# A change to a kernel

A Trainium2 kernel in Tile for eight cores. Each change is traced through the code before it is run; then its result is given, and at the end why.

## The inputs

From the reference program:

~~~python
kernel_name = 'mk_recurrent_d1_jaxref_r8_307a46'
~~~

The reference program's inputs, by name, type and shape, before any split over the cores:

~~~text
L0_attn_x: bfloat16 [2, 2048, 128]
L0_attn_cpe1_w: bfloat16 [128, 1, 3]
L0_attn_cpe1_b: bfloat16 [128]
L0_attn_norm1_g: bfloat16 [128]
L0_attn_norm1_b: bfloat16 [128]
L0_attn_in_w: bfloat16 [128, 128]
L0_attn_in_b: bfloat16 [128]
L0_attn_actp_w: bfloat16 [128, 128]
L0_attn_actp_b: bfloat16 [128]
L0_attn_dwc_w: bfloat16 [128, 1, 3]
L0_attn_dwc_b: bfloat16 [128]
L0_attn_qk_w: bfloat16 [128, 256]
L0_attn_qk_b: bfloat16 [256]
L0_attn_lepe_w: bfloat16 [128, 1, 3]
L0_attn_lepe_b: bfloat16 [128]
L0_attn_out_w: bfloat16 [128, 128]
L0_attn_out_b: bfloat16 [128]
L0_attn_cpe2_w: bfloat16 [128, 1, 3]
L0_attn_cpe2_b: bfloat16 [128]
L0_attn_norm2_g: bfloat16 [128]
L0_attn_norm2_b: bfloat16 [128]
L0_attn_fc1_w: bfloat16 [128, 512]
L0_attn_fc1_b: bfloat16 [512]
L0_attn_fc2_w: bfloat16 [512, 128]
L0_attn_fc2_b: bfloat16 [128]
L0_ffn_Wg: bfloat16 [8, 128]
L0_ffn_W1: bfloat16 [8, 256, 128]
L0_ffn_W2: bfloat16 [8, 256, 128]
L0_ffn_W3: bfloat16 [8, 128, 256]
~~~

## The kernel

This version passes the check below.

~~~python
import contextlib
import numpy as np
import ml_dtypes
import concourse.bass as bass
import concourse.tile as tile
from concourse import mybir
from concourse.libnrt import PhysicalAddress, get_dma_mask_from_physical, logical_to_physical_core_id
BF = mybir.dt.bfloat16
F32 = mybir.dt.float32
ACTF = mybir.ActivationFunctionType
OP = mybir.AluOpType
NB = ml_dtypes.bfloat16
C_ID, C_CEN, C_J = 0, 128, 256
KC = 258
C_HM, C_HM2, C_F9, C_E9, C_P0 = 0, 128, 272, 400, 528
KD = 784
def input_shard_spec():
    return {}
def _const_tables():
    t = np.zeros((128, KC), np.float32)
    u = np.zeros((128, KD), np.float32)
    p = np.arange(128)
    t[:, C_ID:C_ID + 128] = np.eye(128)
    t[:, C_CEN:C_CEN + 128] = np.eye(128) - 1.0 / 128
    t[:, C_J] = 1.0 / 128
    same = (p[:, None] // 8) == (p[None, :] // 8)
    u[:, C_HM:C_HM + 128] = same
    u[:, C_HM2:C_HM2 + 128] = same / 2048.0
    u[:, C_HM2 + 128:C_HM2 + 144] = (p[:, None] // 8 == np.arange(16)[None, :]) / 2048.0
    u[p, C_F9 + p % 8] = 1.0
    u[:, C_E9 + 8] = 1.0
    u[0, C_P0:C_P0 + 128] = 1.0
    u[1, C_P0 + 128:C_P0 + 256] = 1.0
    return t.astype(NB), u.astype(NB)
def _ptabs():
    t = np.zeros((8, 72, 144), np.float32)
    w = np.zeros((8, 3, 520), np.float32)
    for me in range(8):
        for r in range(8):
            if r // 4 != me // 4:
                continue
            for i in range(8):
                t[me, r * 9 + i, i:128:8] = 1.0
            t[me, r * 9 + 8, 128:144] = 1.0
        w[me, 0, :] = 1.0
        w[me, 1, 4] = 1.0 if me % 4 == 0 else 0.0
        w[me, 2, 515] = 1.0 if me % 4 == 3 else 0.0
    return t.astype(NB), w.astype(NB)
def _edge():
    t = np.zeros((8, 128, 5), np.float32)
    for me in range(8):
        l, r = me % 4 == 0, me % 4 == 3
        t[me, :, 0] = 0.0 if l else 1.0
        t[me, :, 1] = 0.0 if r else 1.0
        t[me, :, 2:5] = 1e-5
        if l:
            t[me, 0:4, 2] = 1e35
            t[me, 0:3, 3] = 1e35
        if r:
            t[me, 4:8, 2] = 1e35
            t[me, 125:128, 4] = 1e35
    return t
def kernel(tc, ins, outs):
    nc = tc.nc
    A = lambda k: ins["L0_attn_" + k]
    x_in = A("x")[:, :, :].rearrange("b n c -> (b n) c")
    od = outs[0][:, :, :].rearrange("b n c -> (b n) c")
    c1, c2 = _const_tables()
    t72, tind = _ptabs()
    ctab = nc.inline_tensor(c1, name="ctab")
    dtab = nc.inline_tensor(c2, name="dtab")
    ptab = nc.inline_tensor(t72, name="ptab")
    itab = nc.inline_tensor(tind, name="itab")
    btab = nc.inline_tensor(_edge(), name="btab")
    wscr = nc.dram_tensor("wscr", [8, 512], BF)
    with contextlib.ExitStack() as ctx:
        sb = ctx.enter_context(tc.sbuf_pool(name="sb", bufs=1))
        wk = ctx.enter_context(tc.sbuf_pool(name="wk", bufs=10))
        psb = ctx.enter_context(tc.psum_pool(name="psb", bufs=2))
        pex = ctx.enter_context(tc.psum_pool(name="pex", bufs=2))
        pey = ctx.enter_context(tc.psum_pool(name="pey", bufs=2))
        pacc = ctx.enter_context(tc.psum_pool(name="pacc", bufs=1))
        T = lambda name, shape, dt=BF: sb.tile(shape, dt, name=name)
        V, S, P, G, Y = nc.vector, nc.scalar, nc.tensor, nc.gpsimd, nc.sync
        def ring(pool, tag):
            def alloc(dt=F32):
                n = 512 if dt == F32 else 1024
                return pool.tile([128, n], dt, name="ps_" + tag, tag=tag)
            return alloc
        PB, P1, P2 = ring(psb, "b"), ring(pex, "e"), ring(pey, "f")
        turn = [0]
        def PX(dt=F32):
            turn[0] += 1
            return (P1, P2)[turn[0] % 2](dt)
        wall = T("wall", [128, 8, 768])
        all72 = T("all72", [72, 128])
        every = T("every", [128, 7, 2, 256])
        ctx.enter_context(tc.manual_schedule())
        cc = ctx.enter_context(tc.collective(replica_groups=[list(range(8))], shared_outs=[wall[:], all72[:], every[:]], sems=4))
        xa = T("xa", [128, 2, 2, 128])
        xh = T("xh", [128, 128])
        edge = T("edge", [128, 5], F32)
        pt72 = T("pt72", [72, 144])
        ind = T("ind", [128, 520])
        con = T("con", [128, KC])
        con2 = T("con2", [128, KD])
        wdB = T("wdB", [128, 128, 3])
        inw = T("inw", [128, 128])
        actw = T("actw", [128, 128])
        qkw = T("qkw", [128, 256])
        wg = T("wg", [128, 128])
        w1o = T("w1o", [128, 2, 128])
        w2o = T("w2o", [128, 2, 128])
        w3o = T("w3o", [128, 256])
        outw = T("outw", [128, 128])
        f1w = T("f1w", [128, 512])
        f2w = T("f2w", [128, 4, 128])
        fc1c = T("fc1c", [128, 4])
        f1bc = T("f1bc", [128, 4], F32)
        qk2 = T("qk2", [128, 256])
        fin2 = T("fin2", [128, 2, 128])
        finb = T("finb", [128, 2, 128], F32)
        ones = T("ones", [128, 264])
        hl = T("hl", [128, 128])
        wtok = T("wtok", [128, 4, 128])
        names = [("cpe1_w", 3), ("cpe1_b", 1), ("dwc_w", 3), ("dwc_b", 1), ("norm1_g", 1), ("norm1_b", 1), ("in_b", 1),
                 ("lepe_w", 3), ("cpe2_w", 3), ("actp_b", 1), ("lepe_b", 1), ("out_b", 1), ("cpe2_b", 1), ("norm2_g", 1), ("norm2_b", 1)]
        at, o = {}, 0
        for n, w in names:
            at[n] = (o, w)
            o += w
        prm = T("prm", [128, o])
        prf = T("prf", [128, o], F32)
        col16 = lambda n: prm[:, at[n][0]:at[n][0] + 1]
        col = lambda n: prf[:, at[n][0]:at[n][0] + 1]
        tap = lambda n, k: prf[:, at[n][0] + k:at[n][0] + k + 1]
        def lp(eng, n):
            o, w = at[n]
            src = A(n)[:, :, :].rearrange("c o k -> c (o k)") if w == 3 else A(n)[:].rearrange("(c o) -> c o", o=1)
            eng.dma_start(out=prm[:, o:o + w], in_=src)
        zz = T("zz", [128, 128])
        epsb = T("epsb", [128, 1], F32)
        warm = T("warm", [128, 1], F32)
        V.memset(zz[:], 0.0)
        V.memset(wg[:], 0.0)
        V.memset(epsb[:], 1e-5)
        V.memset(xh[:], 0.0)
        pid = Y.partition_id()
        Y.dma_start(out=xa[:], in_=x_in[bass.ds(pid * 512, 512), :].rearrange("(c p j) d -> p c j d", c=2, j=2))
        S.dma_start(out=con[:], in_=ctab[:, :])
        lp(S, "cpe1_w")
        S.dma_start(out=wg[0:8, :], in_=ins["L0_ffn_Wg"][:, :])
        S.activation(out=warm[:], in_=epsb[:], func=ACTF.Sqrt)
        Y.dma_start(out=xh[0:4, :], in_=x_in[bass.ds((pid * 512 + 4092) % 4096, 4), :])
        Y.dma_start(out=xh[4:8, :], in_=x_in[bass.ds((pid * 512 + 512) % 4096, 4), :])
        for n in ("cpe1_b", "norm1_g", "dwc_w", "dwc_b", "norm1_b", "in_b", "out_b", "lepe_w", "cpe2_w", "cpe2_b", "norm2_g"):
            lp(G, n)
        V.memset(ind[:], 0.0)
        V.memset(qk2[:], 0.0)
        V.memset(qk2[0:2, :], 1.0)
        Y.dma_start(out=w1o[:], in_=ins["L0_ffn_W1"][bass.ds(pid, 1), :, :].rearrange("o (p j) d -> p (o j) d", j=2))
        Y.dma_start(out=edge[:], in_=btab[bass.ds(pid, 1), :, :].rearrange("o p k -> (o p) k"))
        Y.dma_start(out=w2o[:], in_=ins["L0_ffn_W2"][bass.ds(pid, 1), :, :].rearrange("o (p j) d -> p (o j) d", j=2))
        Y.dma_start(out=w3o[:], in_=ins["L0_ffn_W3"][bass.ds(pid, 1), :, :].rearrange("o d h -> (o d) h"))
        Y.dma_start(out=wdB[:].rearrange("p c k -> p (c k)"), in_=A("dwc_w")[:, :, :].rearrange("c o k -> (o) (c k)").broadcast_to([128, 384]))
        Y.dma_start(out=inw[:], in_=A("in_w")[:, :])
        Y.dma_start(out=ind[0:3, :], in_=itab[bass.ds(pid, 1), :, :].rearrange("o p k -> (o p) k"))
        Y.dma_start(out=qkw[:], in_=A("qk_w")[:, :])
        Y.dma_start(out=qk2[0:1, :], in_=A("qk_b")[None, :])
        Y.dma_start(out=con2[:], in_=dtab[:, :])
        Y.dma_start(out=actw[:], in_=A("actp_w")[:, :])
        Y.dma_start(out=pt72[:], in_=ptab[bass.ds(pid, 1), :, :].rearrange("o p k -> (o p) k"))
        lp(Y, "actp_b")
        lp(Y, "lepe_b")
        ident = con[:, C_ID:C_ID + 128]
        cen = con[:, C_CEN:C_CEN + 128]
        half = T("half", [128, 8], F32)
        m1 = T("m1", [128, 1], F32)
        mv = T("mv", [128, 5, 2], F32)
        V.memset(half[:], -0.5)
        V.memset(m1[:], -1.0)
        eps6 = T("eps6", [128, 1], F32)
        V.memset(eps6[:], 1e-6)
        V.memset(mv[:, 4, :], 1.0)
        V.memset(ones[:], 1.0)
        V.memset(hl[:], 0.0)
        V.memset(wtok[:], 0.0)
        pfs = [pacc.tile([128, 512], F32, name=f"pf{c}") for c in range(2)]
        pfc = [p[:, 0:256] for p in pfs]
        def keep(k):
            for _ in range(k):
                P.matmul(pfc[0][:, 0:128], lhsT=zz[:], rhs=zz[:], start=True, stop=True, skip_group_check=True)
        def diag(D, base, n):
            for k in range(3):
                G.tensor_scalar(out=D[k][:], in0=base, scalar1=tap(n, k), scalar2=1.0, op0=OP.mult, op1=OP.mult)
        D1c, D1, DL, D2c, D2 = ([T(f"{n}{k}", [128, 128]) for k in range(3)] for n in ("D1c", "D1", "DL", "D2c", "D2"))
        keep(30)
        oB = at["lepe_w"][0]
        cx = at["cpe2_w"][0] + 1
        V.tensor_copy(out=prf[:, 0:3:2], in_=prm[:, 0:3:2])
        V.tensor_scalar(out=prf[:, 1:2], in0=prm[:, 1:2], scalar1=1.0, scalar2=None, op0=OP.add)
        for k in range(3):
            V.tensor_scalar(out=D1c[k][:], in0=cen, scalar1=tap("cpe1_w", k), scalar2=None, op0=OP.mult)
            S.activation(out=D1[k][:], in_=ident, func=ACTF.Identity, scale=tap("cpe1_w", k))
        st = T("st", [128, 5, 6], F32)
        for cj in range(4):
            V.bn_stats(out=st[:, cj, :], in_=xa[:, cj // 2, cj % 2, :])
        pxr = PX(BF)
        for cj in range(4):
            P.transpose(pxr[:, cj * 128:(cj + 1) * 128], xa[:, cj // 2, cj % 2, :], ident)
        xr = T("xr", [128, 520])
        S.copy(out=xr[:, 0:256], in_=pxr[:, 0:256])
        pgt = PB(BF)
        P.transpose(pgt[:, 0:128], wg[:], ident)
        P.transpose(pgt[:, 128:256], xh[:], ident)
        S.copy(out=xr[:, 256:512], in_=pxr[:, 256:512])
        wgT = T("wgT", [128, 8])
        S.copy(out=wgT[:], in_=pgt[:, 0:8])
        S.copy(out=xr[:, 512:520], in_=pgt[:, 128:136])
        keep(3)
        pca, pcb = PB(), PB()
        P.matmul(pca[:, 0:256], lhsT=cen, rhs=xr[:, 0:256], start=True, stop=True)
        P.matmul(pcb[:, 0:264], lhsT=cen, rhs=xr[:, 256:520], start=True, stop=True)
        pb = PX()
        P.matmul(pb[:, 8:16], lhsT=cen, rhs=wgT[:], start=True, stop=True)
        P.matmul(pb[:, 0:1], lhsT=cen, rhs=col16("cpe1_b"), start=True, stop=True)
        for cj in range(4):
            V.bn_aggr(out=mv[:, cj, :], in_=st[:, cj, :])
        V.bn_stats(out=st[0:8, 4, :], in_=xh[0:8, :])
        sd = T("sd", [128, 5], F32)
        S.activation(out=sd[:, 0:4], in_=mv[:, 0:4, 1], func=ACTF.Sqrt, bias=epsb[:])
        V.bn_aggr(out=mv[0:8, 4, :], in_=st[0:8, 4, :])
        rsb = T("rsb", [128, 5])
        rs0 = T("rs0", [128, 4], F32)
        xc = T("xc", [128, 520])
        S.copy(out=xc[:, 0:256], in_=pca[:, 0:256])
        with nc.allow_low_precision("scale"):
            V.reciprocal(out=rsb[:, 0:4], in_=sd[:, 0:4])
        S.activation(out=sd[:, 4:5], in_=mv[:, 4:5, 1], func=ACTF.Sqrt, bias=edge[:, 2:3])
        S.copy(out=xc[:, 256:520], in_=pcb[:, 0:264])
        bb = T("bb", [128, 16], F32)
        wgc = T("wgc", [128, 16])
        V.tensor_copy(out=wgc[:, 0:8], in_=pb[:, 8:16])
        V.tensor_copy(out=bb[:, 0:1], in_=pb[:, 0:1])
        V.reciprocal(out=rs0[:], in_=sd[:, 0:4])
        V.tensor_tensor(out=wgc[:, 8:16], in0=pb[:, 8:16], in1=wgc[:, 0:8], op=OP.subtract)
        hf = T("hf", [128, 5], F32)
        V.tensor_scalar(out=hf[:], in0=prm[:, 4:9], scalar1=0.5, scalar2=None, op0=OP.mult)
        keep(4)
        psa, psc = PB(), pfs[1]
        for j in range(2):
            P.matmul(psa[:, 128 * j:128 * j + 128], lhsT=rsb[:, j:j + 1].broadcast_to([128, 128]), rhs=ident, start=True, stop=True)
        for j in range(2):
            P.matmul(psc[:, 128 * j:128 * j + 128], lhsT=rsb[:, 2 + j:3 + j].broadcast_to([128, 128]), rhs=ident, start=True, stop=True)
        with nc.allow_low_precision("scale"):
            V.reciprocal(out=rsb[:, 4:5], in_=sd[:, 4:5])
        P.matmul(psc[:, 256:264], lhsT=rsb[:, 4:5].broadcast_to([128, 128]), rhs=ident[:, 0:8], start=True, stop=True)
        pg = PX()
        for cj in range(4):
            P.matmul(pg[:, cj * 16:cj * 16 + 16], lhsT=xr[:, cj * 128:cj * 128 + 128], rhs=wgc[:], start=True, stop=True)
        xn = T("xn", [128, 520])
        xnv = [xn[:, 4 + 256 * c:260 + 256 * c].rearrange("q (p j) -> q j p", j=2) for c in range(2)]
        v3 = lambda a: a.rearrange("q (j p) -> q j p", j=2)
        V.tensor_tensor(out=xnv[0], in0=v3(xc[:, 0:256]), in1=v3(psa[:, 0:256]), op=OP.mult)
        c1x, c1r = v3(xc[:, 256:512]), v3(psc[:, 0:256])
        V.tensor_tensor(out=xnv[1][:, :, 0:4], in0=c1x[:, :, 0:4], in1=c1r[:, :, 0:4], op=OP.mult)
        for o, c in ((0, 0), (4, 516)):
            V.tensor_tensor(out=xn[:, c:c + 4], in0=xc[:, 512 + o:516 + o], in1=psc[:, 256 + o:260 + o], op=OP.mult)
        V.tensor_tensor(out=xnv[1][:, :, 4:128], in0=c1x[:, :, 4:128], in1=c1r[:, :, 4:128], op=OP.mult)
        lg2 = T("lg2", [128, 4, 16], F32)
        wsum = T("wsum", [128, 1], F32)
        V.tensor_copy(out=lg2[:].rearrange("p a b -> p (a b)"), in_=pg[:, 0:64])
        V.reduce_sum(out=wsum[:], in_=hf[:, 0:3], axis=mybir.AxisListType.X)
        inwk = [T(f"inwk{k}", [128, 128]) for k in range(3)]
        inwg = T("inwg", [128, 128])
        wmine = T("wmine", [128, 768])
        pw12 = PX(BF)
        for j in range(2):
            P.transpose(pw12[:, j * 128:(j + 1) * 128], w1o[:, j, :], ident)
        for j in range(2):
            P.transpose(pw12[:, 256 + j * 128:384 + j * 128], w2o[:, j, :], ident)
        S.copy(out=wmine[:, 0:512], in_=pw12[:, 0:512])
        ch1 = [(1, 262), (263, 256)]
        ycs = T("ycs", [128, 520])
        sq = T("sq", [128, 520])
        py1 = []
        def conv1(ci):
            c0, n = ch1[ci]
            py = PB()
            py1.append(py)
            for k in range(3):
                P.matmul(py[:, 0:n], lhsT=D1c[k][:], rhs=xn[:, c0 - 1 + k:c0 - 1 + k + n], start=(k == 0), stop=(k == 2))
            S.activation(out=sq[:, c0:c0 + n], in_=py[:, 0:n], func=ACTF.Square, bias=bb[:, 0:1])
        conv1(0)
        pbi = PX()
        P.matmul(pbi[:, 0:1], lhsT=inw[:], rhs=col16("norm1_b"), start=True, stop=True)
        V.tensor_tensor(out=bb[:, 1:2], in0=pbi[:, 0:1], in1=col16("in_b"), op=OP.add)
        pw3 = PX(BF)
        w3v = w3o[:].rearrange("d (p j) -> d j p", j=2)
        for j in range(2):
            P.transpose(pw3[:, j * 128:(j + 1) * 128], w3v[:, j, :], ident)
        V.tensor_copy(out=wmine[:, 512:768], in_=pw3[:, 0:256])
        cc.remote_dma_broadcast_einops(wall[:], wmine[:], remote_sem=cc.sems[0], repeat="R p f -> S p R f")
        cc.wait_inc(cc.sems[0], 16, acquire=[wall[:]])
        conv1(1)
        S.activation(out=inwg[:], in_=inw[:], func=ACTF.Identity, scale=hf[:, 4:5])
        lg = T("lg", [128, 4, 8], F32)
        srt = T("srt", [128, 4, 8], F32)
        s12 = T("s12", [128, 4], F32)
        dl = T("dl", [128, 4, 8], F32)
        msk = T("msk", [128, 4, 8], F32)
        th = T("th", [128, 4, 8], F32)
        G.tensor_scalar(out=hl[:, 0:1], in0=bb[:, 1:2], scalar1=wsum[:], scalar2=hf[:, 3:4], op0=OP.mult, op1=OP.add)
        G.tensor_scalar(out=hl[:, 1:3], in0=hf[:, 0:3:2], scalar1=bb[:, 1:2], scalar2=-1.0, op0=OP.mult, op1=OP.mult)
        for k in range(3):
            G.tensor_tensor(out=inwk[k][:], in0=inwg[:], in1=wdB[:, :, k], op=OP.mult)
        G.tensor_tensor(out=lg[:], in0=lg2[:, :, 0:8], in1=lg2[:, :, 8:16], op=OP.add)
        G.tensor_tensor(out=lg[:], in0=lg[:], in1=rs0[:].unsqueeze(2).broadcast_to([128, 4, 8]), op=OP.mult)
        G.tensor_copy(out=prf[:, oB:oB + 6], in_=prm[:, oB:oB + 6])
        G.tensor_copy(out=prf[:, 3:11], in_=prm[:, 3:11])
        diag(DL, ident, "lepe_w")
        G.tensor_scalar(out=prf[:, cx:cx + 1], in0=prf[:, cx:cx + 1], scalar1=1.0, scalar2=1.0, op0=OP.add, op1=OP.mult)
        actg = T("actg", [128, 128])
        xn1 = T("xn1", [128, 520])
        xi = T("xi", [128, 520])
        act = T("act", [128, 520])
        def var_cols(sqt, pc):
            pv = PX()
            for i, (c, a, b) in enumerate(pc):
                P.matmul(pv[:, i:i + 1], lhsT=sqt[:, c:c + 128], rhs=con[:, C_J:C_J + 1], start=True, stop=True)
            return pv
        def spread(rr, pc, alloc):
            pB = alloc()
            o = 0
            for i, (c, a, b) in enumerate(pc):
                P.matmul(pB[:, o:o + b - a], lhsT=rr[:, i:i + 1].broadcast_to([128, 128]), rhs=ident[:, a:b], start=True, stop=True)
                o += b - a
            return pB, o
        pcs = [[(1, 0, 128), (126, 3, 128), (135, 119, 128)], [(263, 0, 125), (388, 0, 3), (391, 0, 128)]]
        sds = [T(f"sd1{ci}", [128, 3], F32) for ci in range(2)]
        rrs = [T(f"rr1{ci}", [128, 3]) for ci in range(2)]
        def ln1_sd(ci):
            pv = var_cols(sq, pcs[ci])
            S.activation(out=sds[ci][:], in_=pv[:, 0:3], func=ACTF.Sqrt, bias=edge[:, 3 + ci:4 + ci])
        def ln1_y(ci):
            c0, n = ch1[ci]
            V.tensor_scalar(out=ycs[:, c0:c0 + n], in0=py1[ci][:, 0:n], scalar1=bb[:, 0:1], scalar2=None, op0=OP.add)
        def ln1_rr(ci):
            with nc.allow_low_precision("scale"):
                V.reciprocal(out=rrs[ci][:], in_=sds[ci][:])
        pBs = []
        def ln1_mul(ci):
            c0, n = ch1[ci]
            V.tensor_tensor(out=xn1[:, c0:c0 + n], in0=ycs[:, c0:c0 + n], in1=pBs[ci][:, 0:n], op=OP.mult)
        ch3 = [(3, 258), (261, 256)]
        lep = T("lep", [128, 520])
        sho = T("sho", [128, 520])
        def conv(D, src, ci, p):
            c0, n = ch3[ci]
            for k in range(3):
                P.matmul(p[:, 0:n], lhsT=D[k][:], rhs=src[:, c0 - 1 + k:c0 - 1 + k + n], start=(k == 0), stop=(k == 2))
        def conv_out(p, dst, ci, bias):
            c0, n = ch3[ci]
            S.activation(out=dst[:, c0:c0 + n], in_=p[:, 0:n], func=ACTF.Identity, bias=bias)
        conv(D1, xn, 0, pfs[1])
        ln1_sd(0)
        ln1_y(0)
        keep(2)
        ln1_sd(1)
        psh = PB()
        conv(D1, xn, 1, psh)
        ln1_rr(0)
        S.activation(out=warm[:], in_=epsb[:], func=ACTF.Tanh)
        pBs.append(spread(rrs[0], pcs[0], PX)[0])
        pr6 = PX(BF)
        P.transpose(pr6[:, 0:128], hl[:], ident)
        ln1_y(1)
        ln1_mul(0)
        V.tensor_tensor(out=bb[:, 11:12], in0=col16("cpe1_b"), in1=col16("out_b"), op=OP.add)
        ln1_rr(1)
        xib = T("xib", [128, 128])
        conv_out(pfs[1], sho, 0, bb[:, 11:12])
        keep(3)
        pBs.append(spread(rrs[1], pcs[1], PX)[0])
        xiv = xi[:, 4:516].rearrange("q (c p j) -> q c j p", c=2, j=2)
        kt = T("kt", [128, 4, 128])
        vt = T("vt", [128, 4, 128])
        chx = [(2, 260), (262, 256)]
        pxs = []
        thx = []
        def xi_mm(ci):
            c0, n = chx[ci]
            px = PX()
            P.matmul(px[:, 0:n], lhsT=xib[:], rhs=ind[:, c0:c0 + n], start=True, stop=False)
            for k in range(3):
                P.matmul(px[:, 0:n], lhsT=inwk[k][:], rhs=xn1[:, c0 - 1 + k:c0 - 1 + k + n], start=False, stop=(k == 2))
            pxs.append(px)
            t = wk.tile([128, 264], BF, name="thx")
            thx.append(t)
            S.activation(out=t[:, 0:n], in_=px[:, 0:n], func=ACTF.Tanh)
        def xi_mul(ci):
            c0, n = chx[ci]
            V.scalar_tensor_tensor(out=xi[:, c0:c0 + n], in0=thx[ci][:, 0:n], scalar=1.0, in1=pxs[ci][:, 0:n], op0=OP.add, op1=OP.mult)
            c = 2 if ci == 0 else 516
            G.tensor_scalar(out=xi[:, c:c + 2], in0=xi[:, c:c + 2], scalar1=edge[:, ci:ci + 1], scalar2=1.0, op0=OP.mult, op1=OP.mult)
        V.tensor_copy(out=xib[:], in_=pr6[:, 0:128])
        xi_mm(0)
        conv_out(psh, sho, 1, bb[:, 11:12])
        ln1_mul(1)
        for cj in range(4):
            V.max(out=srt[:, cj, :], in_=lg[:, cj, :])
        V.tensor_tensor(out=s12[:], in0=srt[:, :, 0], in1=srt[:, :, 1], op=OP.add)
        V.tensor_tensor(out=msk[:], in0=lg[:], in1=srt[:, :, 1:2].broadcast_to([128, 4, 8]), op=OP.is_ge)
        V.scalar_tensor_tensor(out=dl[:], in0=s12[:].unsqueeze(2).broadcast_to([128, 4, 8]), scalar=-0.5, in1=lg[:], op0=OP.mult, op1=OP.add)
        S.activation(out=th[:], in_=dl[:], func=ACTF.Tanh)
        keep(4)
        xi_mm(1)
        V.scalar_tensor_tensor(out=wtok[:, :, 0:8], in0=th[:], scalar=1.0, in1=msk[:], op0=OP.add, op1=OP.mult)
        xi_mul(0)
        pw = PX(BF)
        for cj in range(4):
            P.transpose(pw[:, cj * 128:(cj + 1) * 128], wtok[:, cj, :], ident)
        wT = T("wT", [128, 512])
        xi_mul(1)
        S.mul(out=wT[:].rearrange("e (c p j) -> e c j p", c=2, j=2), in_=pw[:, 0:512].rearrange("e (c j p) -> e c j p", c=2, j=2), mul=0.25)
        for c in (3, 516):
            G.tensor_scalar(out=sho[:, c:c + 1], in0=sho[:, c:c + 1], scalar1=edge[:, c // 516:c // 516 + 1], scalar2=1.0, op0=OP.mult, op1=OP.mult)
        diag(D2c, cen, "cpe2_w")
        G.tensor_scalar(out=actg[:], in0=actw[:], scalar1=col("norm1_g"), scalar2=1.0, op0=OP.mult, op1=OP.mult)
        Y.dma_start(out=wscr[:, :], in_=wT[0:8, :])
        wB = T("wB", [128, 8, 512])
        for h in range(1, 4):
            Y.dma_start(out=wB[:, 2 * h:2 * h + 2, :].rearrange("p e t -> p (e t)"), in_=wscr[2 * h:2 * h + 2, :].rearrange("e (o t) -> o (e t)", o=1).broadcast_to([128, 1024]))
        lp(Y, "norm2_b")
        Y.dma_start(out=outw[:], in_=A("out_w")[:, :])
        Y.dma_start(out=f1w[:], in_=A("fc1_w")[:, :])
        Y.dma_start(out=fc1c[:], in_=A("fc1_b")[:].rearrange("(k p) -> p k", p=128))
        Y.dma_start(out=f2w[:], in_=A("fc2_w")[:, :].rearrange("(k p) d -> p k d", p=128))
        Y.dma_start(out=fin2[:, 0, :], in_=A("cpe2_b")[None, :].broadcast_to([128, 128]))
        Y.dma_start(out=fin2[:, 1, :], in_=A("fc2_b")[None, :].broadcast_to([128, 128]))
        pks = []
        ek = T("ek", [128, 512])
        ktf = kt[:].rearrange("p a b -> p (a b)")
        vtf = vt[:].rearrange("p a b -> p (a b)")
        def k_mm(c):
            pk = PX()
            for j in range(2):
                o = j * 128
                P.matmul(pk[:, o:o + 128], lhsT=xiv[:, c, j, :], rhs=qkw[:, 128:256], start=True, stop=False)
                P.matmul(pk[:, o:o + 128], lhsT=ones[:, 0:128], rhs=qk2[:, 128:256], start=False, stop=True)
            pks.append(pk)
            S.activation(out=ek[:, 256 * c:256 * c + 256], in_=pk[:, 0:256], func=ACTF.Exp, bias=m1[:])
        def k_out(c):
            V.scalar_tensor_tensor(out=ktf[:, 256 * c:256 * c + 256], in0=ek[:, 256 * c:256 * c + 256], scalar=1.0, in1=pks[c][:, 0:256], op0=OP.min, op1=OP.max)
        pvt = PB(BF)
        def v_tr(c):
            for j in range(2):
                P.transpose(pvt[:, (2 * c + j) * 128:(2 * c + j + 1) * 128], xiv[:, c, j, :], ident)
        k_mm(0)
        v_tr(0)
        k_mm(1)
        v_tr(1)
        k_out(0)
        V.tensor_copy(out=vtf[:], in_=pvt[:, 0:512])
        k_out(1)
        xo = xn[:, 4:516]
        xws = [T(f"xw{e}", [128, 512]) for e in range(8)]
        def xw_p(e):
            p = P2()
            P.matmul(p[:], lhsT=con2[:, C_P0 + 128 * e:C_P0 + 128 * e + 128], rhs=wT[:], start=True, stop=True)
            V.tensor_tensor(out=xws[e][:], in0=xo, in1=p[:], op=OP.mult)
        q = T("q", [128, 520])
        def q_mm(ci, pq):
            c0, n = ch3[ci]
            P.matmul(pq[:, 0:n], lhsT=qkw[:, 0:128], rhs=xi[:, c0:c0 + n], start=True, stop=False)
            P.matmul(pq[:, 0:n], lhsT=qk2[:, 0:128], rhs=ones[:, 0:n], start=False, stop=True)
            eq = wk.tile([128, 264], BF, name="eq")
            S.activation(out=eq[:, 0:n], in_=pq[:, 0:n], func=ACTF.Exp, bias=m1[:])
            return lambda: V.scalar_tensor_tensor(out=q[:, c0:c0 + n], in0=eq[:, 0:n], scalar=1.0, in1=pq[:, 0:n], op0=OP.min, op1=OP.max)
        ggs = {}
        s1s = {}
        def p1(i):
            e, j = i // 2, i % 2
            p = P1()
            P.matmul(p[:], lhsT=wall[:, e, j * 128:(j + 1) * 128], rhs=xo, start=True, stop=True)
            s1s[i] = wk.tile([128, 512], BF, name="s1")
            S.activation(out=s1s[i][:], in_=p[:], func=ACTF.Silu)
        q0 = q_mm(0, PB())
        q1 = q_mm(1, pfs[1])
        pkv = P1()
        pc9 = pfs[0][:, 256:384]
        pls = [PB()]
        conv(DL, xi, 0, pls[0])
        for cj in range(4):
            P.matmul(pkv[:, 0:128], lhsT=vt[:, cj, :], rhs=kt[:, cj, :], start=(cj == 0), stop=(cj == 3))
        for cj in range(4):
            P.matmul(pc9, lhsT=con2[:, C_E9:C_E9 + 128], rhs=kt[:, cj, :], start=(cj == 0), stop=False, skip_group_check=True)
        kvm = T("kvm", [128, 128])
        q0()
        V.tensor_tensor(out=kvm[:], in0=pkv[:, 0:128], in1=con2[:, C_HM:C_HM + 128], op=OP.mult)
        p1(0)
        P.matmul(pc9, lhsT=con2[:, C_F9:C_F9 + 128], rhs=kvm[:], start=False, stop=True, skip_group_check=True)
        mine9 = T("mine9", [9, 128])
        V.tensor_copy(out=mine9[:], in_=pfs[0][0:9, 256:384])
        cc.remote_dma_broadcast_einops(all72[:], mine9[:], remote_sem=cc.sems[1], repeat="R p f -> S (R p) f")
        cc.wait_inc(cc.sems[1], 16, acquire=[all72[:]])
        p1(1)
        xw_p(0)
        pls.append(PB())
        conv(DL, xi, 1, pls[1])
        xw_p(1)
        q1()
        V.tensor_copy(out=prf[:, oB + 6:oB + 11], in_=prm[:, oB + 6:oB + 11])
        pb2 = pfs[1]
        P.matmul(pb2[:, 0:1], lhsT=actw[:], rhs=col16("norm1_b"), start=True, stop=True)
        P.matmul(pb2[:, 1:2], lhsT=cen, rhs=col16("cpe2_b"), start=True, stop=True)
        V.tensor_tensor(out=bb[:, 2:3], in0=pb2[:, 0:1], in1=col("actp_b"), op=OP.add)
        V.tensor_copy(out=bb[:, 3:4], in_=pb2[:, 1:2])
        def xw(e, eng):
            eng.tensor_tensor(out=xws[e][:], in0=xo, in1=wB[:, e, :], op=OP.mult)
        def p2(i):
            e, j = i // 2, i % 2
            p = P2()
            P.matmul(p[:], lhsT=wall[:, e, 256 + j * 128:384 + j * 128], rhs=xws[e][:], start=True, stop=True)
            ggs[i] = wk.tile([128, 512], BF, name="gg")
            V.tensor_tensor(out=ggs[i][:], in0=s1s.pop(i)[:], in1=p[:], op=OP.mult)
        def pf_mm(i, cs=(0, 1)):
            e, j = i // 2, i % 2
            gv = ggs[i][:].rearrange("q (c p j) -> q c j p", c=2, j=2)
            for c, t in [(c, t) for c in cs for t in range(2)]:
                P.matmul(pfc[c][:, t * 128:t * 128 + 128], lhsT=gv[:, c, t, :], rhs=wall[:, e, 512 + j * 128:640 + j * 128],
                         start=(i == 0 and t == 0), stop=(i == 15), skip_group_check=True)
        LA = 3
        def step(i):
            p2(i)
            if i > 1:
                pf_mm(i - 2)
            if i + LA < 16:
                p1(i + LA)
        kvb = T("kvb", [128, 144])
        a3 = T("a3", [128, 520])
        x2 = T("x2", [128, 520])
        qz = T("qz", [128, 520])
        xcs = T("xcs", [128, 512])
        sq2 = T("sq2", [128, 512])
        xn2 = T("xn2", [128, 512])
        hT = T("hT", [128, 2, 2, 2, 256])
        pcd = [[(3, 0), (131, 0), (133, 126)], [(261, 0), (389, 0)]]
        def act_mm(ci):
            c0, n = ch3[ci]
            pa = PB()
            P.matmul(pa[:, 0:n], lhsT=actg[:], rhs=xn1[:, c0:c0 + n], start=True, stop=True)
            S.activation(out=act[:, c0:c0 + n], in_=pa[:, 0:n], func=ACTF.Silu, bias=bb[:, 2:3])
        rze = T("rze", [128, 5, 128])
        def den():
            pd = PB()
            for i, (c, a) in enumerate(pcd[0] + pcd[1]):
                P.matmul(pd[:, 16 * i:16 * i + 16], lhsT=q[:, c:c + 128], rhs=kvb[:, 128:144], start=True, stop=True)
            dn = T("dn", [128, 80], F32)
            S.activation(out=dn[:], in_=pd[:, 0:80], func=ACTF.Identity, bias=eps6[:])
            rz = T("rz", [128, 80])
            with nc.allow_low_precision("scale"):
                V.reciprocal(out=rz[:], in_=dn[:])
            S.copy(out=rze[:].rearrange("p m (h d) -> p (m h) d", d=8), in_=rz[:].unsqueeze(2).broadcast_to([128, 80, 8]))
        def scale_q(ci):
            c0, n = ch3[ci]
            pz = PB()
            o = 0
            for i, (c, a) in enumerate(pcd[ci]):
                P.matmul(pz[:, o:o + 128 - a], lhsT=rze[:, 3 * ci + i, :], rhs=ident[:, a:128], start=True, stop=True)
                o += 128 - a
            V.tensor_tensor(out=qz[:, c0:c0 + n], in0=q[:, c0:c0 + n], in1=pz[:, 0:n], op=OP.mult)
        def lepe_attn(ci):
            c0, n = ch3[ci]
            pl = PB()
            P.matmul(pl[:, 0:n], lhsT=ident, rhs=lep[:, c0:c0 + n], start=True, stop=False)
            P.matmul(pl[:, 0:n], lhsT=kvb[:, 0:128], rhs=qz[:, c0:c0 + n], start=False, stop=True)
            V.tensor_tensor(out=a3[:, c0:c0 + n], in0=act[:, c0:c0 + n], in1=pl[:, 0:n], op=OP.mult)
        def out_proj(ci):
            c0, n = ch3[ci]
            p = PB()
            P.matmul(p[:, 0:n], lhsT=outw[:], rhs=a3[:, c0:c0 + n], start=True, stop=True)
            V.tensor_tensor(out=x2[:, c0:c0 + n], in0=sho[:, c0:c0 + n], in1=p[:, 0:n], op=OP.add)
        def conv2(c):
            py = PB()
            for k in range(3):
                P.matmul(py[:, 0:256], lhsT=D2c[k][:], rhs=x2[:, 3 + 256 * c + k:3 + 256 * c + k + 256], start=(k == 0), stop=(k == 2))
            S.activation(out=sq2[:, 256 * c:256 * c + 256], in_=py[:, 0:256], func=ACTF.Square, bias=bb[:, 3:4])
            S.activation(out=xcs[:, 256 * c:256 * c + 256], in_=py[:, 0:256], func=ACTF.Identity, bias=bb[:, 3:4])
        rr2 = {}
        pc2 = [[(256 * c, 0, 128), (256 * c + 128, 0, 128)] for c in range(2)]
        def ln2a(c):
            pv = PB()
            for i in range(2):
                P.matmul(pv[:, i:i + 1], lhsT=sq2[:, 256 * c + 128 * i:256 * c + 128 * i + 128], rhs=con[:, C_J:C_J + 1], start=True, stop=True)
            vv = T(f"vv{c}", [128, 2], F32)
            V.tensor_scalar(out=vv[:], in0=pv[:, 0:2], scalar1=1e-5, scalar2=None, op0=OP.add)
            rr2[c] = T(f"rr2{c}", [128, 2])
            G.tensor_tensor(out=rr2[c][:], in0=vv[:], in1=half[:, 0:2], op=OP.pow)
        def ln2b(c):
            pB, o = spread(rr2[c], pc2[c], PB)
            V.tensor_tensor(out=xn2[:, 256 * c:256 * c + 256], in0=xcs[:, 256 * c:256 * c + 256], in1=pB[:, 0:256], op=OP.mult)
        f1g = T("f1g", [128, 512])
        phs = {}
        psos = []
        def f1bias():
            p = PB()
            for k in range(4):
                P.matmul(p[:, k:k + 1], lhsT=f1w[:, k * 128:(k + 1) * 128], rhs=col16("norm2_b"), start=True, stop=True)
            V.tensor_tensor(out=f1bc[:], in0=p[:, 0:4], in1=fc1c[:], op=OP.add)
        def fc1(c, h, alloc):
            ph = alloc()
            phs[c, h] = ph
            for i in range(2):
                k = 2 * h + i
                P.matmul(ph[:, 256 * i:256 * i + 256], lhsT=f1g[:, k * 128:(k + 1) * 128], rhs=xn2[:, 256 * c:256 * c + 256], start=True, stop=True)
        def gelu(c, h):
            for i in range(2):
                k = 2 * h + i
                S.activation(out=hT[:, c, h, i, :], in_=phs[c, h][:, 256 * i:256 * i + 256], func=ACTF.Gelu, bias=f1bc[:, k:k + 1])
        tg = T("tg", [128, 512])
        so = T("so", [128, 512])
        ob = T("ob", [128, 512])
        def s_pre(c):
            if not psos:
                psos.append(P1())
            pso = psos[0][:, 256 * c:256 * c + 256]
            for j in range(2):
                o = pso[:, j * 128:(j + 1) * 128]
                for k in range(3):
                    b0 = 3 + 256 * c + k
                    P.matmul(o, lhsT=x2[:, b0:b0 + 256].rearrange("q (p j) -> q j p", j=2)[:, j, :], rhs=D2[k][:], start=(c == 0 and j == 0 and k == 0), stop=False, skip_group_check=True)
        def s_post(c):
            pso = psos[0][:, 256 * c:256 * c + 256]
            for k in range(4):
                for j in range(2):
                    P.matmul(pso[:, j * 128:(j + 1) * 128], lhsT=hT[:, c, k // 2, k % 2, :].rearrange("q (p j) -> q j p", j=2)[:, j, :], rhs=f2w[:, k, :],
                             start=False, stop=(k == 3), skip_group_check=True)
        def s_out(c):
            V.tensor_tensor(out=so[:, 256 * c:256 * c + 256], in0=finb[:].rearrange("p j d -> p (j d)"), in1=psos[0][:, 256 * c:256 * c + 256], op=OP.add)
        def fin(c):
            h = slice(256 * c, 256 * c + 256)
            S.activation(out=tg[:, h], in_=pfc[c], func=ACTF.Silu, scale=2.0)
            tmp = wk.tile([128, 256], BF, name="tmp")
            V.tensor_tensor(out=tmp[:], in0=tg[:, h], in1=so[:, h], op=OP.mult)
            V.tensor_tensor(out=ob[:, h], in0=tmp[:], in1=xa[:, c, :, :].rearrange("p j d -> p (j d)"), op=OP.add)
        xw(2, G)
        xw(3, G)
        p1(2)
        conv_out(pls[0], lep, 0, col("lepe_b"))
        conv_out(pls[1], lep, 1, col("lepe_b"))
        step(0)
        act_mm(0)
        act_mm(1)
        for c in (3, 516):
            G.tensor_scalar(out=act[:, c:c + 1], in0=act[:, c:c + 1], scalar1=edge[:, c // 516:c // 516 + 1], scalar2=1.0, op0=OP.mult, op1=OP.mult)
        for e in range(4, 8):
            xw(e, G)
        for j in range(2):
            G.tensor_tensor(out=finb[:, j, :], in0=fin2[:, 0, :], in1=fin2[:, 1, :], op=OP.add)
        step(1)
        pe = PB()
        P.matmul(pe[:, 0:144], lhsT=all72[:], rhs=pt72[:], start=True, stop=True)
        V.tensor_tensor(out=kvb[:], in0=pe[:, 0:144], in1=con2[:, C_HM2:C_HM2 + 144], op=OP.mult)
        step(2)
        den()
        step(3)
        scale_q(0)
        scale_q(1)
        step(4)
        lepe_attn(0)
        lepe_attn(1)
        step(5)
        out_proj(0)
        out_proj(1)
        step(6)
        f1bias()
        step(7)
        conv2(0)
        conv2(1)
        G.tensor_scalar(out=f1g[:], in0=f1w[:], scalar1=col("norm2_g"), scalar2=1.0, op0=OP.mult, op1=OP.mult)
        step(8)
        ln2a(0)
        ln2a(1)
        diag(D2, ident, "cpe2_w")
        step(9)
        step(10)
        ln2b(0)
        ln2b(1)
        step(11)
        fc1(0, 0, PB)
        step(12)
        fc1(0, 1, PB)
        s_pre(0)
        step(13)
        fc1(1, 0, P1)
        gelu(0, 0)
        gelu(0, 1)
        s_pre(1)
        step(14)
        fc1(1, 1, PB)
        step(15)
        gelu(1, 0)
        gelu(1, 1)
        s_post(0)
        s_post(1)
        s_out(0)
        s_out(1)
        pf_mm(14, (0,))
        pf_mm(15, (0,))
        pf_mm(14, (1,))
        pf_mm(15, (1,))
        for c in range(2):
            fin(c)
            Y.dma_start(out=od[256 * c:256 * c + 256, :].rearrange("(p j) d -> p j d", j=2),
                        in_=ob[:, 256 * c:256 * c + 256].rearrange("p (j d) -> p j d", j=2))
            for arm in tc.SwitchCoreId([mybir.EngineType.Pool, mybir.EngineType.SP], n=128):
                r = arm.logical % 8
                base = arm.logical - r
                phys = [logical_to_physical_core_id(base + i, arm.node_id_4) for i in range(8)]
                if r:
                    to = PhysicalAddress.from_phys(phys[0], node_id=arm.node_id_4)
                    cc.remote_dma(every[:, r - 1, c, :], ob[:, 256 * c:256 * c + 256], remote_sem=cc.sems[2 + c],
                                  pid=to.pnc, routing_id=to.rid,
                                  dma_engine_mask=get_dma_mask_from_physical(phys[r], phys[0]))
                else:
                    inc = sum(bin(get_dma_mask_from_physical(phys[i], phys[0])).count("1") for i in range(1, 8))
                    cc.wait_inc(cc.sems[2 + c], inc, acquire=[every[:, :, c, :]])
                    Y.dma_start(out=od[512:4096, :].rearrange("(r c p j) d -> c p r (j d)", c=2, j=2, r=7)[c], in_=every[:, :, c, :])
~~~

## The check

Each version is built for the chip and then run in the instruction-level simulator with its race detector on. The run must end, and the outputs must be finite and agree with the reference within bounds. A version can fail by a data race, a semaphore race, a deadlock, NaN or inf, wrong values, a read of memory that it has not written, or a refusal by the build. The simulator fills memory that was never written with NaN and refuses most reads of bytes that still belong to an earlier tile. Tile gives a tile its slot at its first write; tiles of one tag take their slots in the order in which the code first writes them, while other ready work may be reordered; a deadlock over slots is found when the kernel is built.

## Change 1, to the kernel above

~~~diff
--- before.py
+++ after.py
@@ -272,7 +272,6 @@
         V.tensor_copy(out=lg2[:].rearrange("p a b -> p (a b)"), in_=pg[:, 0:64])
         V.reduce_sum(out=wsum[:], in_=hf[:, 0:3], axis=mybir.AxisListType.X)
         inwk = [T(f"inwk{k}", [128, 128]) for k in range(3)]
-        inwg = T("inwg", [128, 128])
         wmine = T("wmine", [128, 768])
         pw12 = PX(BF)
         for j in range(2):
@@ -300,10 +299,10 @@
         for j in range(2):
             P.transpose(pw3[:, j * 128:(j + 1) * 128], w3v[:, j, :], ident)
         V.tensor_copy(out=wmine[:, 512:768], in_=pw3[:, 0:256])
+        V.tensor_tensor(out=inwk[0][:], in0=inw[:], in1=wdB[:, :, 0], op=OP.mult)
         cc.remote_dma_broadcast_einops(wall[:], wmine[:], remote_sem=cc.sems[0], repeat="R p f -> S p R f")
         cc.wait_inc(cc.sems[0], 16, acquire=[wall[:]])
         conv1(1)
-        S.activation(out=inwg[:], in_=inw[:], func=ACTF.Identity, scale=hf[:, 4:5])
         lg = T("lg", [128, 4, 8], F32)
         srt = T("srt", [128, 4, 8], F32)
         s12 = T("s12", [128, 4], F32)
@@ -312,15 +311,14 @@
         th = T("th", [128, 4, 8], F32)
         G.tensor_scalar(out=hl[:, 0:1], in0=bb[:, 1:2], scalar1=wsum[:], scalar2=hf[:, 3:4], op0=OP.mult, op1=OP.add)
         G.tensor_scalar(out=hl[:, 1:3], in0=hf[:, 0:3:2], scalar1=bb[:, 1:2], scalar2=-1.0, op0=OP.mult, op1=OP.mult)
-        for k in range(3):
-            G.tensor_tensor(out=inwk[k][:], in0=inwg[:], in1=wdB[:, :, k], op=OP.mult)
+        for k in range(1, 3):
+            G.tensor_tensor(out=inwk[k][:], in0=inw[:], in1=wdB[:, :, k], op=OP.mult)
         G.tensor_tensor(out=lg[:], in0=lg2[:, :, 0:8], in1=lg2[:, :, 8:16], op=OP.add)
         G.tensor_tensor(out=lg[:], in0=lg[:], in1=rs0[:].unsqueeze(2).broadcast_to([128, 4, 8]), op=OP.mult)
         G.tensor_copy(out=prf[:, oB:oB + 6], in_=prm[:, oB:oB + 6])
         G.tensor_copy(out=prf[:, 3:11], in_=prm[:, 3:11])
         diag(DL, ident, "lepe_w")
         G.tensor_scalar(out=prf[:, cx:cx + 1], in0=prf[:, cx:cx + 1], scalar1=1.0, scalar2=1.0, op0=OP.add, op1=OP.mult)
-        actg = T("actg", [128, 128])
         xn1 = T("xn1", [128, 520])
         xi = T("xi", [128, 520])
         act = T("act", [128, 520])
@@ -344,7 +342,7 @@
             S.activation(out=sds[ci][:], in_=pv[:, 0:3], func=ACTF.Sqrt, bias=edge[:, 3 + ci:4 + ci])
         def ln1_y(ci):
             c0, n = ch1[ci]
-            V.tensor_scalar(out=ycs[:, c0:c0 + n], in0=py1[ci][:, 0:n], scalar1=bb[:, 0:1], scalar2=None, op0=OP.add)
+            V.tensor_scalar(out=ycs[:, c0:c0 + n], in0=py1[ci][:, 0:n], scalar1=bb[:, 0:1], scalar2=hf[:, 4:5], op0=OP.add, op1=OP.mult)
         def ln1_rr(ci):
             with nc.allow_low_precision("scale"):
                 V.reciprocal(out=rrs[ci][:], in_=sds[ci][:])
@@ -376,10 +374,8 @@
         P.transpose(pr6[:, 0:128], hl[:], ident)
         ln1_y(1)
         ln1_mul(0)
-        V.tensor_tensor(out=bb[:, 11:12], in0=col16("cpe1_b"), in1=col16("out_b"), op=OP.add)
         ln1_rr(1)
         xib = T("xib", [128, 128])
-        conv_out(pfs[1], sho, 0, bb[:, 11:12])
         keep(3)
         pBs.append(spread(rrs[1], pcs[1], PX)[0])
         xiv = xi[:, 4:516].rearrange("q (c p j) -> q c j p", c=2, j=2)
@@ -404,33 +400,22 @@
             c = 2 if ci == 0 else 516
             G.tensor_scalar(out=xi[:, c:c + 2], in0=xi[:, c:c + 2], scalar1=edge[:, ci:ci + 1], scalar2=1.0, op0=OP.mult, op1=OP.mult)
         V.tensor_copy(out=xib[:], in_=pr6[:, 0:128])
+        V.tensor_tensor(out=bb[:, 11:12], in0=col16("cpe1_b"), in1=col16("out_b"), op=OP.add)
         xi_mm(0)
-        conv_out(psh, sho, 1, bb[:, 11:12])
         ln1_mul(1)
         for cj in range(4):
             V.max(out=srt[:, cj, :], in_=lg[:, cj, :])
+        xi_mul(0)
+        xi_mm(1)
         V.tensor_tensor(out=s12[:], in0=srt[:, :, 0], in1=srt[:, :, 1], op=OP.add)
         V.tensor_tensor(out=msk[:], in0=lg[:], in1=srt[:, :, 1:2].broadcast_to([128, 4, 8]), op=OP.is_ge)
         V.scalar_tensor_tensor(out=dl[:], in0=s12[:].unsqueeze(2).broadcast_to([128, 4, 8]), scalar=-0.5, in1=lg[:], op0=OP.mult, op1=OP.add)
+        xi_mul(1)
         S.activation(out=th[:], in_=dl[:], func=ACTF.Tanh)
-        keep(4)
-        xi_mm(1)
         V.scalar_tensor_tensor(out=wtok[:, :, 0:8], in0=th[:], scalar=1.0, in1=msk[:], op0=OP.add, op1=OP.mult)
-        xi_mul(0)
-        pw = PX(BF)
-        for cj in range(4):
-            P.transpose(pw[:, cj * 128:(cj + 1) * 128], wtok[:, cj, :], ident)
-        wT = T("wT", [128, 512])
-        xi_mul(1)
-        S.mul(out=wT[:].rearrange("e (c p j) -> e c j p", c=2, j=2), in_=pw[:, 0:512].rearrange("e (c j p) -> e c j p", c=2, j=2), mul=0.25)
         for c in (3, 516):
             G.tensor_scalar(out=sho[:, c:c + 1], in0=sho[:, c:c + 1], scalar1=edge[:, c // 516:c // 516 + 1], scalar2=1.0, op0=OP.mult, op1=OP.mult)
         diag(D2c, cen, "cpe2_w")
-        G.tensor_scalar(out=actg[:], in0=actw[:], scalar1=col("norm1_g"), scalar2=1.0, op0=OP.mult, op1=OP.mult)
-        Y.dma_start(out=wscr[:, :], in_=wT[0:8, :])
-        wB = T("wB", [128, 8, 512])
-        for h in range(1, 4):
-            Y.dma_start(out=wB[:, 2 * h:2 * h + 2, :].rearrange("p e t -> p (e t)"), in_=wscr[2 * h:2 * h + 2, :].rearrange("e (o t) -> o (e t)", o=1).broadcast_to([128, 1024]))
         lp(Y, "norm2_b")
         Y.dma_start(out=outw[:], in_=A("out_w")[:, :])
         Y.dma_start(out=f1w[:], in_=A("fc1_w")[:, :])
@@ -453,13 +438,23 @@
         def k_out(c):
             V.scalar_tensor_tensor(out=ktf[:, 256 * c:256 * c + 256], in0=ek[:, 256 * c:256 * c + 256], scalar=1.0, in1=pks[c][:, 0:256], op0=OP.min, op1=OP.max)
         pvt = PB(BF)
+        pw = PX(BF)
+        wT = T("wT", [128, 512])
+        wB = T("wB", [128, 8, 512])
         def v_tr(c):
             for j in range(2):
                 P.transpose(pvt[:, (2 * c + j) * 128:(2 * c + j + 1) * 128], xiv[:, c, j, :], ident)
         k_mm(0)
-        v_tr(0)
+        conv_out(pfs[1], sho, 0, bb[:, 11:12])
         k_mm(1)
-        v_tr(1)
+        for c in range(2):
+            v_tr(c)
+        for cj in range(4):
+            P.transpose(pw[:, cj * 128:(cj + 1) * 128], wtok[:, cj, :], ident)
+        S.mul(out=wT[:].rearrange("e (c p j) -> e c j p", c=2, j=2), in_=pw[:, 0:512].rearrange("e (c j p) -> e c j p", c=2, j=2), mul=0.25)
+        for e in range(2, 8):
+            Y.dma_start(out=wB[:, e, :], in_=wT[e:e + 1, :].unsqueeze(1).broadcast_to([1, 128, 512]))
+        conv_out(psh, sho, 1, bb[:, 11:12])
         k_out(0)
         V.tensor_copy(out=vtf[:], in_=pvt[:, 0:512])
         k_out(1)
@@ -489,14 +484,11 @@
         q1 = q_mm(1, pfs[1])
         pkv = P1()
         pc9 = pfs[0][:, 256:384]
-        pls = [PB()]
-        conv(DL, xi, 0, pls[0])
         for cj in range(4):
             P.matmul(pkv[:, 0:128], lhsT=vt[:, cj, :], rhs=kt[:, cj, :], start=(cj == 0), stop=(cj == 3))
         for cj in range(4):
             P.matmul(pc9, lhsT=con2[:, C_E9:C_E9 + 128], rhs=kt[:, cj, :], start=(cj == 0), stop=False, skip_group_check=True)
         kvm = T("kvm", [128, 128])
-        q0()
         V.tensor_tensor(out=kvm[:], in0=pkv[:, 0:128], in1=con2[:, C_HM:C_HM + 128], op=OP.mult)
         p1(0)
         P.matmul(pc9, lhsT=con2[:, C_F9:C_F9 + 128], rhs=kvm[:], start=False, stop=True, skip_group_check=True)
@@ -505,13 +497,15 @@
         cc.remote_dma_broadcast_einops(all72[:], mine9[:], remote_sem=cc.sems[1], repeat="R p f -> S (R p) f")
         cc.wait_inc(cc.sems[1], 16, acquire=[all72[:]])
         p1(1)
+        q0()
+        pls = [PB(), PB()]
+        conv(DL, xi, 0, pls[0])
         xw_p(0)
-        pls.append(PB())
+        q1()
         conv(DL, xi, 1, pls[1])
         xw_p(1)
-        q1()
         V.tensor_copy(out=prf[:, oB + 6:oB + 11], in_=prm[:, oB + 6:oB + 11])
-        pb2 = pfs[1]
+        pb2 = pfs[0][:, 384:386]
         P.matmul(pb2[:, 0:1], lhsT=actw[:], rhs=col16("norm1_b"), start=True, stop=True)
         P.matmul(pb2[:, 1:2], lhsT=cen, rhs=col16("cpe2_b"), start=True, stop=True)
         V.tensor_tensor(out=bb[:, 2:3], in0=pb2[:, 0:1], in1=col("actp_b"), op=OP.add)
@@ -549,8 +543,8 @@
         def act_mm(ci):
             c0, n = ch3[ci]
             pa = PB()
-            P.matmul(pa[:, 0:n], lhsT=actg[:], rhs=xn1[:, c0:c0 + n], start=True, stop=True)
-            S.activation(out=act[:, c0:c0 + n], in_=pa[:, 0:n], func=ACTF.Silu, bias=bb[:, 2:3])
+            P.matmul(pa[:, 0:n], lhsT=actw[:], rhs=xn1[:, c0:c0 + n], start=True, stop=True)
+            S.activation(out=act[:, c0:c0 + n], in_=pa[:, 0:n], func=ACTF.Silu, bias=bb[:, 2:3], scale=2.0)
         rze = T("rze", [128, 5, 128])
         def den():
             pd = PB()
@@ -646,9 +640,9 @@
             V.tensor_tensor(out=ob[:, h], in0=tmp[:], in1=xa[:, c, :, :].rearrange("p j d -> p (j d)"), op=OP.add)
         xw(2, G)
         xw(3, G)
-        p1(2)
         conv_out(pls[0], lep, 0, col("lepe_b"))
         conv_out(pls[1], lep, 1, col("lepe_b"))
+        p1(2)
         step(0)
         act_mm(0)
         act_mm(1)
@@ -663,17 +657,17 @@
         P.matmul(pe[:, 0:144], lhsT=all72[:], rhs=pt72[:], start=True, stop=True)
         V.tensor_tensor(out=kvb[:], in0=pe[:, 0:144], in1=con2[:, C_HM2:C_HM2 + 144], op=OP.mult)
         step(2)
+        step(3)
         den()
-        step(3)
+        step(4)
         scale_q(0)
         scale_q(1)
-        step(4)
+        step(5)
         lepe_attn(0)
         lepe_attn(1)
-        step(5)
+        step(6)
         out_proj(0)
         out_proj(1)
-        step(6)
         f1bias()
         step(7)
         conv2(0)
~~~

### Trace

1. Hunks in order.
 - `inwg` tile dropped. `inwk[0]` is built on V before the wall broadcast, and `inwk[1..2]` on G from raw `inw`.
 - `actg` dropped. `ln1_y` gains `scalar2=hf[:, 4:5]`.
 - `bb[:, 11:12]` moves after `xib`. Both `conv_out(..., sho, ...)` calls leave the LN1 region, and `keep(4)` goes.
 - `xi_mm(1)`, `xi_mul(0)` and `xi_mul(1)` are reordered.
 - `pw`, `wT` and `wB` move down. The DRAM bounce through `wscr` becomes six SBUF-to-SBUF broadcasts.
 - `conv_out(pfs[1], sho, 0)` lands after `k_mm(0)`, and `conv_out(psh, sho, 1)` after the wB DMAs.
 - `pls`, `q0()` and `q1()` are reordered. `pb2` becomes `pfs[0][:, 384:386]`.
 - `act_mm` uses `actw` with `scale=2.0`. `p1(2)` moves below the two `conv_out(pls[...], lep, ...)` calls, and `den`, `scale_q`, `lepe_attn` and `out_proj` shift against the steps.

2. Is the norm1 scaling still complete? Column offsets in `prm` are cpe1_w 0-2, cpe1_b 3, dwc_w 4-6, dwc_b 7, norm1_g 8. `hf` is `prm[:, 4:9]*0.5`, so `hf[:, 4:5]` is g/2. Now `ycs` = (y+b)·g/2, so `xn1` carries g/2. Formerly `inwg` = inw·g/2, so the input path has the same product. The act path was g·actw on plain `xn1`; it is now `actw` on the g/2 version. `scale=2.0` restores it, and the bias is added after the scale as the Trainium skill's "ScalarE: Activation LUTs" gives (func(scale·in + bias)). `sq` still comes from `py`. Both scalars, `bb` and `hf`, are F32, so the two-scalar dtype rule holds. The algebra agrees.

3. Are `inwk` inputs present? `inw` and `wdB` come by Y DMA long before. `inwk[0]` is [128,128], and `wdB[:, :, 0]` is [128,128] with step 3, both in SBUF. It is written before `xi_mm(0)`. No mention of `inwg` or `actg` is left: the loop reads `inw`, and `act_mm` reads `actw`.

4. Does the PX ring deadlock, given `pw = PX(BF)` is called before `k_mm` but written after? Counting calls: pxr 1 (P2), pb 2 (P1), pg 3, pw12 4, pbi 5, pw3 6, pv0 7, pv1 8, spread0 9, pr6 10, spread1 11, px0 12 (P1), px1 13 (P2), pw 14 (P1), pk0 15 (P2), pk1 16 (P1).
 - P1 first writes run pr6, px0, pk1, pw, pkv. pk1 takes pr6's slot, freed by the `xib` copy. pw takes px0's, freed by `xi_mul(0)`. pkv takes pk1's, freed by `k_out(1)`, or pw's, freed by `S.mul`, whichever frees first. `p1(0)` takes the other of these two.
 - P2: px1 takes spread0's slot, freed by `ln1_mul(0)`. pk0 takes spread1's, freed by `ln1_mul(1)`. `xw_p(0)` takes px1's, freed by `xi_mul(1)`.
 Every release precedes in its queue, so there is no cycle.

5. PB ring with `psh` held longer: py1[0], py1[1], psh, pvt, q0's bank, pls[0], pls[1].
 - psh takes py1[0]'s slot (`ln1_y(0)`). pvt takes py1[1]'s (`ln1_y(1)`).
 - The q0 bank takes whichever of psh's and pvt's slots frees first: psh's by `conv_out(psh, sho, 1, ...)`, issued on S before the exp of q, or pvt's by the `vtf` copy.
 - pls[0] takes the other of these two. pls[1] takes q0's, freed by `q0()`, which V issues earlier.
 - `act_mm(0)` needs pls[0], freed by its `conv_out`.
 The S chain tanh(th), exp, `conv_out`, `S.mul` waits only on V, PE and Pool work placed before. The chain is acyclic.

6. `pfs[1]` holds conv(D1) for `sho` until `conv_out(pfs[1], sho, 0)`. Who overwrites it? `q_mm(1, pfs[1])` comes later in program order, so the dependency is a tracked one. `keep` writes only `pfc[0]`.

7. `pb2` inside `pfs[0]`: its `start=True` matmuls clear written bits over the whole bank, per "PSUM — Partial Sum Buffer". Is an accumulation open there? pc9 closes with `stop=True` on the F9 matmul, before `mine9`. The FFN sums in `pfc[0]` begin with `pf_mm(0)` in `step(2)`, whose first matmul starts anew. Columns 384:386 are disjoint from 256:384 and data is not cleared, so `mine9` keeps its source.

8. The new wB DMA: `in_=wT[e:e+1, :].unsqueeze(1).broadcast_to([1, 128, 512])` into `wB[:, e, :]`. There are 65,536 elements on each side, source partition from dim 0 alone, with zero step inside the row; a source may repeat. Ranks differ, [1,128,512] against [128,512]; whether the builder minds is not shown in the printed lines. `wT` rows 2..7 come from `S.mul` over all 128 partitions. `xw_p` covers e = 0 and 1.

9. Now `sho`. The old order wrote it with both `conv_out` calls and then masked columns 3 and 516. In the new text, where is the mask? It remains as context, right after the `wtok` line:
 `for c in (3, 516): G.tensor_scalar(out=sho[:, c:c + 1], in0=sho[:, c:c + 1], scalar1=edge[...] ...)`.
 The two `conv_out` calls now stand after `k_mm(0)` and after the wB DMAs, both below that loop. Is there any earlier writer of `sho`? `sho = T("sho", [128, 520])` is only a tile call. The memset lines name zz, wg, epsb, xh, ind, qk2, half, m1, eps6, mv, ones, hl and wtok; `sho` is absent. So the first trip, c = 3, reads 128 bf16 values that no instruction has written. The second, c = 516, does the same.

10. Could reordering rescue it? The dependency tracking follows program order: the G read and write of column 3 precede the S write, so the S write has to wait behind G and cannot be hoisted before it. The read is of unwritten bytes on every schedule. The multiply by `edge` is no cure, since NaN times 0 or 1 is NaN.

11. What follows if that read were let through? `conv_out(pfs[1], sho, 0)` covers columns 3..260 and `conv_out(psh, sho, 1)` covers 261..516, so the NaN is overwritten, but the mask is lost. Then `x2[:, 3]` on cores 0 and 4 and `x2[:, 516]` on cores 3 and 7 keep the unmasked value, as `out_proj` adds `sho`. `conv2(0)` and `s_pre(0)` read column 3 at k = 0, so boundary tokens would be wrong. That is second in line.

12. The remaining moves: `den` after `step(3)` still follows `kvb`, written after `step(1)`; `scale_q` follows `rze`; `lepe_attn` follows `qz` and `lep`; `out_proj` precedes `conv2`. `q0()` and `q1()` precede `den`. These stay ordered.

13. Weighing: the slot rings, the algebra and the banks hold. The mask loop ahead of both writers of `sho` is certain on every schedule and is met early, in the first third of the kernel. A NaN on the way is that same event, and the wrong boundary values lie behind it. A build refusal of the wB source shape is only possible. The forecast is a read of never-written memory at `in0=sho[:, c:c + 1]`, c = 3.

Verdict before the run: it reads memory that it has not written, or goes out of bounds (chance of passing: 3 in 100).

### Result

The version read memory that it had not written, or went out of bounds.

~~~text
concourse.bass_interp.WorkerFailure: Worker process crashed during simulation: 1 (exit code 1), 2 (exit code 1), 3 (exit code 1), 4 (exit code 1), 5 (exit code 1), 6 (exit code 1), 8 (exit code 1)
Worker 1 raised RuntimeError: Attempt to read data for sbuf tensor sho_394 (id: 92) accessed memory that's uninitialized
(The other workers' errors are in this exception's `raised`, and on stderr.)
~~~

## Trying a fix

Step 9 found it: worker 1's `sho_394` (id 92) is the tile whose columns 3 and 516 the moved mask loop reads before either `conv_out`. The masks must follow both writers and precede `out_proj`, so the loop belongs right after `conv_out(psh, sho, 1, ...)`, which restores step 11's boundary values.

~~~diff
--- before.py
+++ after.py
@@ -414,6 +414,4 @@
         S.activation(out=th[:], in_=dl[:], func=ACTF.Tanh)
         V.scalar_tensor_tensor(out=wtok[:, :, 0:8], in0=th[:], scalar=1.0, in1=msk[:], op0=OP.add, op1=OP.mult)
-        for c in (3, 516):
-            G.tensor_scalar(out=sho[:, c:c + 1], in0=sho[:, c:c + 1], scalar1=edge[:, c // 516:c // 516 + 1], scalar2=1.0, op0=OP.mult, op1=OP.mult)
         diag(D2c, cen, "cpe2_w")
         lp(Y, "norm2_b")
@@ -456,4 +454,6 @@
             Y.dma_start(out=wB[:, e, :], in_=wT[e:e + 1, :].unsqueeze(1).broadcast_to([1, 128, 512]))
         conv_out(psh, sho, 1, bb[:, 11:12])
+        for c in (3, 516):
+            G.tensor_scalar(out=sho[:, c:c + 1], in0=sho[:, c:c + 1], scalar1=edge[:, c // 516:c // 516 + 1], scalar2=1.0, op0=OP.mult, op1=OP.mult)
         k_out(0)
         V.tensor_copy(out=vtf[:], in_=pvt[:, 0:512])
~~~

Columns 3..260 and 261..516 are then written before columns 3 and 516 are masked, and `out_proj` reads them later. Pool now waits for Activation's `conv_out`, whose inputs need no later Pool work, so no cycle arises. No tile is added. The remaining risk is a second fault hidden behind the crash, in the `wB` broadcasts from `wT` or in `pb2`; the ring and bank counts make it unlikely. Chance of passing: 88 in 100.

The patched version passed the check.

The run confirms that masking columns 3 and 516 after both `conv_out` calls ends the uninitialized read; the values agree with the reference, in the simulator only, since nothing was run on a chip. The patch cures the fault and gives up no part of the change. The try calls the mask loop moved, but change 1 left that loop in place and moved the two `conv_out` calls below it; only the patch moves the loop.

## Why change 1 failed

The deciding rule comes from the stated check: a read of never-written memory is refused. Tile keeps the program order between the mask loop and the later writes of the same columns, so no schedule escapes. Before the change both `conv_out` calls stood above the loop.

The result on a chip would be wrong too (not run): the `conv_out` writes would overwrite the masked columns, leaving `sho` unmasked at column 3 on cores 0 and 4 and at 516 on cores 3 and 7, which `out_proj` passes to `x2`.

The trace in hindsight. The forecast was right. Step 9 decided it, by asking who writes `sho` before the mask loop, and step 10 rightly excluded reordering; both hold. "in the first third of the kernel" in step 13 is off: in the printed text the loop lies past the middle.

Step 8 left open whether the builder accepts the [1, 128, 512] source against [128, 512]. The message comes from simulation and the patched version passes with that DMA, so the check accepts it. The same pass shows no fault in what steps 4 to 7 traced.

To carry over. When the writes of a buffer are moved later, look for in-place updates of that buffer left at the old place: here the mask both read unwritten bytes and would have been overwritten.
